# A change to a kernel

A Trainium2 kernel in raw Bass. Each change is traced through the code before it is run; then its result is given, and at the end why.

## The inputs

From the reference program:

~~~python
kernel_name = 'mk_xattn_ffn_d1_seqx_r2_9add9e'
~~~

The reference program's inputs, by name, type and shape:

~~~text
x: float32 [8, 512, 1024]
ctx_2048: float32 [8, 512, 1024]
L0_xattn_time_decay: float32 [1024]
L0_xattn_time_first: float32 [1024]
L0_ffn_Wg: float32 [1024, 4]
L0_ffn_bg: float32 [4]
L0_ffn_W1: float32 [4, 1024, 4096]
L0_ffn_W2: float32 [4, 4096, 1024]
~~~

## The kernel

This version passes the check below. Parts that the changes do not touch are left out, as marked.

~~~python
from contextlib import ExitStack
import concourse.bass as bass
from concourse import mybir
P = 128
F32 = mybir.dt.float32
F32R = mybir.dt.float32r
BF16 = mybir.dt.bfloat16
U32 = mybir.dt.uint32
ALU = mybir.AluOpType
ACT = mybir.ActivationFunctionType
AX_X = mybir.AxisListType.X
LN_EPS = 1e-5
EXP_LN_TABLE = 6
TOPK = 2
def at_least(engine, semaphore, value):
    if isinstance(value, int) and value <= 0:
        return
    engine.wait_ge(semaphore, value)
def token_mixing(nc, x, v, time_decay, time_first, w_gate, b_gate, out, z_dram, logits, ident):
    B, T, C = x.shape
    TT = T // P
    CC = C // P
    E = w_gate.shape[1]
    HALF = 512
    XB = 3
    NOW = 3
    RING = 4
# ... lines 28 to 31 left out
    with ExitStack() as ctx:
        def sb(name, shape, dt=F32):
            return ctx.enter_context(nc.sbuf_tensor(name, shape, dt))
        def ps(name, shape, dt=F32):
            return ctx.enter_context(nc.psum_tensor(name, shape, dt))
        def sem(name):
            return ctx.enter_context(nc.semaphore(name))
# ... lines 39 to 47 left out
        z_t = sb("z_t", [P, 2, CC, P])
        wg_sb = sb("wg_sb", [P, CC, E])
        bg_sb = sb("bg_sb", [P, E])
        td_sb = sb("td_sb", [P, CC])
        tf_sb = sb("tf_sb", [P, CC])
        decay = sb("decay", [P, CC])
        scale_a = sb("scale_a", [P, CC])
        scale_b = sb("scale_b", [P, CC])
        eps = sb("eps", [P, 1])
        two = sb("two", [P, 1])
        bn = sb("bn", [P, 2, TT, 2, 6])
        mv = sb("mv", [P, 2, TT, 2])
        ln_tmp = sb("ln_tmp", [P, 2, 4, TT])
        rstd = sb("rstd", [P, 2, TT])
        shift = sb("shift", [P, 2, TT])
        ps_dn = ps("ps_dn", [P, 2, 2, T])
        ps_y = ps("ps_y", [P, 2, HALF])
        ps_z = ps("ps_z", [P, HALF])
        ps_lg = ps("ps_lg", [P, HALF])
        x_in = [[sem(f"x_in{buf}_{t}") for t in range(TT)] for buf in range(XB)]
        v_in = [[sem(f"v_in{par}_{t}") for t in range(TT)] for par in range(2)]
        x1_out = sem("x1_out")
        z_out = sem("z_out")
        par_in = sem("par_in")
        eps_set = sem("eps_set")
        clipped = sem("clipped")
        dec_exp = sem("dec_exp")
        params_ready = sem("params_ready")
        ident_zero = sem("ident_zero")
        ident_ready = sem("ident_ready")
        bn_done = [sem("bn_in_done"), sem("bn_out_done")]
        mv_ready = [sem("mv_in_ready"), sem("mv_out_ready")]
        log_done = [sem("log_in_done"), sem("log_out_done")]
        seed_ready = [sem("seed_in_ready"), sem("seed_out_ready")]
        refine = sem("refine")
        ln_ready = [sem("ln_in_ready"), sem("ln_out_ready")]
        ek_ready = sem("ek_ready")
        ekv_ready = sem("ekv_ready")
        first_ekv = sem("first_ekv")
# ... lines 87 to 96 left out
        x1_ready = sem("x1_ready")
        z_ready = sem("z_ready")
        zt_ready = sem("zt_ready")
        zt_copied = sem("zt_copied")
        lg_done = sem("lg_done")
# ... lines 102 to 104 left out
        IN, OUT = 0, 1
        def z_buffer(b):
            return ek[:, (B - 1) % 2] if b == B - 1 else z_sb[:]
        def wide(k):
            return x_sb[0:E, B % XB, 0, k * T:(k + 1) * T]
        block = ctx.enter_context(nc.Block())
        @block.sync
        def _(sp):
            with nc.allow_non_contiguous_dma(reason="per-channel parameters, a few KB"):
                sp.dma_start(td_sb[:], time_decay.rearrange("(c p) -> p c", p=P)).then_inc(par_in, 16)
                sp.dma_start(tf_sb[:], time_first.rearrange("(c p) -> p c", p=P)).then_inc(par_in, 16)
            sp.dma_start(wg_sb[:], w_gate.rearrange("(c p) e -> p c e", p=P)).then_inc(par_in, 16)
            sp.dma_start(bg_sb[:], b_gate.unsqueeze(0).to_broadcast([P, E])).then_inc(par_in, 16)
            def load_x(b):
                for t in range(TT):
                    at_least(sp, x1_ready, 2 * TT * (b - XB) + TT + t + 1)
                    sp.dma_start(x_sb[:, b % XB, t], x_dram[b, :, t]).then_inc(x_in[b % XB][t], 16)
            def load_v(b):
                at_least(sp, dn_t_ready, CC * (b - 1))
                for t in range(TT):
                    sp.dma_start(v_sb[:, b % 2, t], v_dram[b, :, t]).then_inc(v_in[b % 2][t], 16)
            def store_x1(b):
                sp.wait_ge(x1_ready, 2 * TT * (b + 1))
                sp.dma_start(out_dram[b], x1_sb[:]).then_inc(x1_out, 16)
            def store_z(b):
                sp.wait_ge(z_ready, TT * (b + 1))
                sp.dma_start(z_out_dram[b], z_buffer(b)).then_inc(z_out, 16)
            load_x(0)
            load_v(0)
            load_x(1)
            for b in range(B):
                if b + 1 < B:
                    load_v(b + 1)
                if b + 2 < B:
                    load_x(b + 2)
                if b:
                    store_x1(b - 1)
                    store_z(b - 1)
            store_x1(B - 1)
            store_z(B - 1)
            sp.wait_ge(x1_out, 16 * B)
            sp.wait_ge(z_out, 16 * B)
        @block.gpsimd
        def _(pool):
            nc.gpsimd.memset(ident[:], 0.0).then_inc(ident_zero, 1)
            pool.wait_ge(ident_zero, 1)
            nc.gpsimd.affine_select(out=ident[:], in_=ident[:], compare_op=ALU.not_equal, fill=1.0, base=0,
                                    pattern=[[-1, P]], channel_multiplier=1).then_inc(ident_ready, 1)
            def weigh_values(b, t):
                pool.wait_ge(ek_ready, TT * b + t + 1)
                pool.wait_ge(v_in[b % 2][t], 16 * (b // 2 + 1))
                nc.gpsimd.tensor_tensor(v_sb[:, b % 2, t], ek[:, b % 2, t], v_sb[:, b % 2, t],
                                        ALU.mult).then_inc(ekv_ready, 1)
            def quotient(b, c):
                pool.wait_ge(recip_ready, CC * b + c + 1)
                nc.gpsimd.tensor_tensor(dn[:, c % RING], dn[:, c % RING],
                                        recip[:, c % 2].unsqueeze(1).to_broadcast([P, 2, T]),
                                        ALU.mult).then_inc(quot_ready, 1)
            def correct(b, c):
                at_least(pool, yt_ready, 2 * TT * (b - 1) + TT * (c // TT + 1))
                pool.wait_ge(factor_ready, CC * b + c + 1)
                nc.gpsimd.tensor_tensor(y_sb[:, c], dn[:, c % RING, 0], dn[:, c % RING, 1],
                                        ALU.mult).then_inc(y_ready, 1)
            for t in range(TT // 2):
                weigh_values(0, t)
            for b in range(B):
                weigh_after = {3: 0, 4: 1, 5: 2, 6: 3} if b == 0 else {0: 0, 2: 1, 4: 2, 6: 3}
                for c in range(CC):
                    quotient(b, c)
                    if b + 1 < B and c in weigh_after:
                        weigh_values(b + 1, weigh_after[c])
                    correct(b, c)
        @block.scalar
        def _(act):
            nc.scalar.add_instruction(mybir.InstLoadActFuncSet(
                act_func_set_id=EXP_LN_TABLE, name=nc.get_next_instruction_name(),
                engine=mybir.EngineType.Activation))
            act.wait_ge(par_in, 64)
            nc.scalar.activation(decay[:], td_sb[:], ACT.Exp).then_inc(dec_exp, 1)
            act.wait_ge(clipped, 2)
            nc.scalar.activation(scale_a[:], scale_a[:], ACT.Exp, scale=-1.0)
            nc.scalar.activation(scale_b[:], scale_b[:], ACT.Exp)
            act.wait_ge(dec_exp, 1)
            nc.scalar.activation(decay[:], decay[:], ACT.Exp, scale=-1.0).then_inc(params_ready, 1)
            act.wait_ge(eps_set, 2)
            def seed(side, b):
                act.wait_ge(mv_ready[side], b + 1)
                nc.scalar.activation(ln_tmp[:, side, 0], mv[:, side, :, 1], ACT.Ln,
                                     bias=eps[:, 0:1]).then_inc(log_done[side], 1)
                act.wait_ge(log_done[side], b + 1)
                nc.scalar.activation(ln_tmp[:, side, 1], ln_tmp[:, side, 0], ACT.Exp,
                                     scale=-0.5).then_inc(seed_ready[side], 1)
            def exp_k(b, t):
                if t == 0:
                    act.wait_ge(ln_ready[IN], b + 1)
                    at_least(act, dn_t_ready, CC * (b - 1))
                nc.scalar.activation(ek[:, b % 2, t], x_sb[:, b % XB, t], ACT.Exp, bias=shift[:, IN, t:t + 1],
                                     scale=rstd[:, IN, t:t + 1]).then_inc(ek_ready, 1)
            def reciprocal(b, c):
                n = CC * b + c
                act.wait_ge(dn_ready, n + 1)
                at_least(act, quot_ready, n - 1)
                nc.scalar.activation(recip[:, c % 2], dn[:, c % RING, 0], ACT.Ln).then_inc(ln_den, 1)
                act.wait_ge(ln_den, n + 1)
                nc.scalar.activation(recip[:, c % 2], recip[:, c % 2], ACT.Exp, scale=-1.0).then_inc(recip_ready, 1)
            def factor(b, c):
                n = CC * b + c
                act.wait_ge(quot_ready, n + 1)
                nc.scalar.activation(dn[:, c % RING, 0], dn[:, c % RING, 0], ACT.Identity, bias=two[:, 0:1],
                                     scale=-1.0).then_inc(factor_ready, 1)
            def copy_z_t(b, i):
                t, h = i // 2, i % 2
                act.wait_ge(zt_ready, CC * b + i + 1)
                at_least(act, lg_done, TT * b + t - 1)
                nc.scalar.copy(z_t[:, t % 2, 4 * h:4 * h + 4].rearrange("p c n -> p (c n)"),
                               ps_z[:]).then_inc(zt_copied, 1)
            def scaled_now(b, c):
                n = CC * b + c
                act.wait_ge(dn_t_ready, n + 1)
                at_least(act, dn_ready, n - NOW + 1)
                nc.scalar.activation(now[:, n % NOW], ps_dn[:, c % 2], ACT.Copy,
                                     scale=scale_b[:, c:c + 1]).then_inc(now_ready, 1)
            def normalise(b, t):
                if t == 0:
                    act.wait_ge(ln_ready[OUT], b + 1)
                    if b != B - 1:
                        at_least(act, z_out, 16 * b)
                        at_least(act, zt_ready, CC * b)
                nc.scalar.activation(z_buffer(b)[:, t], x1_sb[:, t], ACT.Identity, bias=shift[:, OUT, t:t + 1],
                                     scale=rstd[:, OUT, t:t + 1]).then_inc(z_ready, 1)
            def batch(b):
                for c in range(CC):
                    before = (b, c - 1) if c else (b - 1, CC - 1)
                    after = (b, c + 1) if c + 1 < CC else (b + 1, 0)
                    if before[0] >= 0:
                        reciprocal(*before)
                    if c == 4 and b:
                        seed(OUT, b - 1)
                    if c == 6 and b + 2 < B:
                        seed(IN, b + 2)
                    if b == 0 and c == 3:
                        seed(IN, 1)
                    if after[0] < B:
                        scaled_now(*after)
                    if b == 0:
                        if 3 <= c <= 6:
                            exp_k(1, c - 3)
                    elif c < TT and b + 1 < B:
                        exp_k(b + 1, c)
                    if c in (5, 6) and b:
                        normalise(b - 1, 2 * (c - 5))
                    if before[0] >= 0:
                        factor(*before)
                    if c in (5, 6) and b:
                        normalise(b - 1, 2 * (c - 5) + 1)
                    if c in (6, 7) and b and b != B - 1:
                        copy_z_t(b - 1, c - 6)
                    if c <= 5 and b >= 2:
                        copy_z_t(b - 2, c + 2)
            seed(IN, 0)
            for t in range(TT):
                exp_k(0, t)
            scaled_now(0, 0)
            for b in range(B):
                batch(b)
            reciprocal(B - 1, CC - 1)
            factor(B - 1, CC - 1)
            def copy_wide(k):
                act.wait_ge(lg_done, TT * (B - 1 + k))
                nc.scalar.copy(wide(k), ps_dn[0:E, 0, k]).then_inc(wide_copied, 1)
            for i in range(4):
                copy_z_t(B - 2, i)
            seed(OUT, B - 1)
            for t in range(TT):
                copy_z_t(B - 2, 4 + t)
                normalise(B - 1, t)
            for i in range(CC):
                copy_z_t(B - 1, i)
                if i == 1:
                    copy_wide(0)
            copy_wide(1)
        @block.vector
        def _(dve):
            nc.vector.memset(eps[:], LN_EPS).then_inc(eps_set, 1)
            nc.vector.memset(two[:], 2.0).then_inc(eps_set, 1)
            dve.wait_ge(par_in, 64)
            nc.vector.tensor_scalar(scale_a[:], tf_sb[:], 0.0, None, ALU.max).then_inc(clipped, 1)
            nc.vector.tensor_scalar(scale_b[:], tf_sb[:], 0.0, None, ALU.min).then_inc(clipped, 1)
            refined_so_far = [0]
            def stats_of(side, src, t, h):
                nc.vector.bn_stats(bn[:, side, t, h], src[:, t, h * HALF:(h + 1) * HALF]).then_inc(bn_done[side], 1)
            def input_stats(b, h):
                for t in range(TT):
                    if h == 0:
                        dve.wait_ge(x_in[b % XB][t], 16 * (b // XB + 1))
                    stats_of(IN, x_sb[:, b % XB], t, h)
            def aggregate(side, b):
                dve.wait_ge(bn_done[side], 2 * TT * (b + 1))
                for t in range(TT):
                    last = nc.vector.bn_aggr(mv[:, side, t], bn[:, side, t].rearrange("p h s -> p (h s)"))
                last.then_inc(mv_ready[side], 1)
            def refined(side, b):
                base = refined_so_far[0]
                refined_so_far[0] += 3
                s0, sq, fix = (ln_tmp[:, side, k] for k in (1, 2, 3))
                dve.wait_ge(seed_ready[side], b + 1)
                nc.vector.scalar_tensor_tensor(sq, s0, -0.5, s0, ALU.mult, ALU.mult).then_inc(refine, 1)
                dve.wait_ge(refine, base + 1)
                nc.vector.scalar_tensor_tensor(fix, mv[:, side, :, 1], LN_EPS, sq, ALU.add,
                                               ALU.mult).then_inc(refine, 1)
                dve.wait_ge(refine, base + 2)
                at_least(dve, (ek_ready, z_ready)[side], TT * b)
                nc.vector.scalar_tensor_tensor(rstd[:, side], fix, 1.5, s0, ALU.add, ALU.mult).then_inc(refine, 1)
                dve.wait_ge(refine, base + 3)
                nc.vector.scalar_tensor_tensor(shift[:, side], mv[:, side, :, 0], -1.0, rstd[:, side],
                                               ALU.mult, ALU.mult).then_inc(ln_ready[side], 1)
            def scan(b, c):
                n = CC * b + c
                dve.wait_ge(now_ready, n + 1)
                for k in range(2):
                    part = ps_dn[:, c % 2, k]
                    nc.vector.tensor_tensor_scan(part, decay[:, c:c + 1].to_broadcast([P, T]), part,
                                                 0.0, ALU.mult, ALU.add).then_inc(scan_done, 1)
            def combine(b, c):
                n = CC * b + c
                dve.wait_ge(scan_done, 2 * n + 2)
                at_least(dve, y_ready, n - RING + 1)
                nc.vector.tensor_copy(dn[:, c % RING, :, 0:1], ps_dn[:, c % 2, :, 0:1])
                nc.vector.scalar_tensor_tensor(dn[:, c % RING, :, 1:T], ps_dn[:, c % 2, :, 0:T - 1],
                                               scale_a[:, c:c + 1], now[:, n % NOW, :, 1:T], ALU.mult,
                                               ALU.add).then_inc(dn_ready, 1)
            def residual(b, h, t):
                i = TT * h + t
                cols = slice(h * HALF, (h + 1) * HALF)
                if i == 0:
                    at_least(dve, x1_out, 16 * b)
                if h == 0:
                    at_least(dve, z_ready, TT * (b - 1) + t + 1)
                dve.wait_ge(yt_ready, 2 * TT * b + i + 1)
                nc.vector.tensor_tensor(x1_sb[:, t, cols], x_sb[:, b % XB, t, cols], ps_y[:, i % 2],
                                        ALU.add).then_inc(x1_ready, 1)
            def output_stats(b, h):
                for t in range(TT):
                    dve.wait_ge(x1_ready, 2 * TT * b + TT * h + t + 1)
                    stats_of(OUT, x1_sb, t, h)
            def chunk(b, c):
                scan(b, c)
                combine(b, c)
            def batch(b):
                chunk(b, 0)
                if b:
                    output_stats(b - 1, 0)
                chunk(b, 1)
                if b:
                    residual(b - 1, 1, 0)
                    residual(b - 1, 1, 1)
                else:
                    input_stats(1, 0)
                chunk(b, 2)
                if b:
                    residual(b - 1, 1, 2)
                    residual(b - 1, 1, 3)
                else:
                    input_stats(1, 1)
                    aggregate(IN, 1)
                scan(b, 3)
                if b == 0:
                    refined(IN, 1)
                combine(b, 3)
                if b:
                    output_stats(b - 1, 1)
                    aggregate(OUT, b - 1)
                scan(b, 4)
                if b:
                    refined(OUT, b - 1)
                combine(b, 4)
                if b + 2 < B:
                    input_stats(b + 2, 0)
                chunk(b, 5)
                if b + 2 < B:
                    input_stats(b + 2, 1)
                    aggregate(IN, b + 2)
                scan(b, 6)
                if b + 2 < B:
                    refined(IN, b + 2)
                combine(b, 6)
                residual(b, 0, 0)
                residual(b, 0, 1)
                chunk(b, 7)
                residual(b, 0, 2)
                residual(b, 0, 3)
            input_stats(0, 0)
            input_stats(0, 1)
            aggregate(IN, 0)
            refined(IN, 0)
            for t in range(TT // 2, TT):
                dve.wait_ge(ek_ready, t + 1)
                dve.wait_ge(v_in[0][t], 16)
                nc.vector.tensor_tensor(v_sb[:, 0, t], ek[:, 0, t], v_sb[:, 0, t], ALU.mult).then_inc(first_ekv, 1)
            dve.wait_ge(params_ready, 1)
            for b in range(B):
                batch(b)
            output_stats(B - 1, 0)
            for t in range(TT):
                residual(B - 1, 1, t)
            output_stats(B - 1, 1)
            aggregate(OUT, B - 1)
            refined(OUT, B - 1)
            dve.wait_ge(router_done, 2)
            nc.vector.tensor_tensor(logits[:], ps_lg[:, 0:TT * B * E].rearrange("p (n e) -> p e n", e=E),
                                    bg_sb[:].unsqueeze(2).to_broadcast([P, E, TT * B]), ALU.add).then_inc(logits_out, 1)
            dve.wait_ge(logits_out, 1)
        @block.tensor
        def _(pe):
            pe.wait_ge(ident_ready, 1)
            pe.wait_ge(par_in, 64)
            def transpose_z(b, i):
                t, h = i // 2, i % 2
                pe.wait_ge(z_ready, TT * b + t + 1)
                at_least(pe, zt_copied, CC * b + i)
                for c in range(4):
                    last = nc.tensor.transpose(ps_z[:, c * P:(c + 1) * P],
                                               z_buffer(b)[:, t, (4 * h + c) * P:(4 * h + c + 1) * P], ident[:])
                last.then_inc(zt_ready, 1)
            def route(b, t):
                col = E * (TT * b + t)
                for h in range(2):
                    pe.wait_ge(zt_copied, CC * b + 2 * t + h + 1)
                    for c in range(4 * h, 4 * h + 4):
                        last = nc.tensor.matmul(ps_lg[:, col:col + E], z_t[:, t % 2, c], wg_sb[:, c],
                                                start=(c == 0), stop=(c == CC - 1))
                last.then_inc(lg_done, 1)
            def transpose_chunk(b, c):
                n = CC * b + c
                at_least(pe, dn_ready, n - 1)
                if c == 0:
                    pe.wait_ge(ek_ready, TT * (b + 1))
                for k, src in enumerate((ek, v_sb)):
                    if k == 1 and c == 0:
                        pe.wait_ge(ekv_ready, TT * b + TT // 2)
                        if b == 0:
                            pe.wait_ge(first_ekv, TT // 2)
                    for t in range(TT):
                        last = nc.tensor.transpose(ps_dn[:, c % 2, k, t * P:(t + 1) * P],
                                                   src[:, b % 2, t, c * P:(c + 1) * P], ident[:])
                last.then_inc(dn_t_ready, 1)
            def transpose_y(b, h, t):
                i = TT * h + t
                pe.wait_ge(y_ready, CC * b + CC // 2 * (h + 1))
                at_least(pe, x1_ready, 2 * TT * b + i - 1)
                for c in range(4):
                    last = nc.tensor.transpose(ps_y[:, i % 2, c * P:(c + 1) * P],
                                               y_sb[:, 4 * h + c, t * P:(t + 1) * P], ident[:])
                last.then_inc(yt_ready, 1)
            def batch(b):
                for c in range(CC):
                    if c + 1 < CC:
                        transpose_chunk(b, c + 1)
                    elif b + 1 < B:
                        transpose_chunk(b + 1, 0)
                    if b:
                        if c == 0:
                            transpose_y(b - 1, 1, 0)
                            transpose_y(b - 1, 1, 1)
                        if c == 1:
                            transpose_y(b - 1, 1, 2)
                            transpose_y(b - 1, 1, 3)
                    if c == 5:
                        transpose_y(b, 0, 0)
                        transpose_y(b, 0, 1)
                    if c == 6:
                        transpose_y(b, 0, 2)
                        transpose_y(b, 0, 3)
                    if c in (6, 7) and b and b != B - 1:
                        transpose_z(b - 1, c - 6)
                    if c <= 5 and b >= 2:
                        transpose_z(b - 2, c + 2)
                        if c % 2 == 0:
                            route(b - 2, c // 2)
                        if c == 5:
                            route(b - 2, TT - 1)
            transpose_chunk(0, 0)
            for b in range(B):
                batch(b)
            def route_wide(b, t):
                k = b - (B - 2)
                pe.wait_ge(zt_copied, CC * b + 2 * t + 2)
                for c in range(CC):
                    last = nc.tensor.matmul(ps_dn[0:E, 0, k, t * P:(t + 1) * P], wg_sb[:, c], z_t[:, t % 2, c],
                                            start=(c == 0), stop=(c == CC - 1))
                last.then_inc(lg_done, 1)
            def logits_back(k):
                pe.wait_ge(wide_copied, k + 1)
                for t in range(TT):
                    col = E * (TT * (B - 2 + k) + t)
                    last = nc.tensor.transpose(ps_lg[:, col:col + E], wide(k)[:, t * P:(t + 1) * P],
                                               ident[0:E, 0:E])
                last.then_inc(router_done, 1)
# ... lines 503 to 519 left out
def feed_forward(nc, w1, w2, z_dram, out_rows, logits, ident):
    E, D, H = w1.shape
    N = z_dram.shape[0]
    NT = N // P
    CAP = N // E
    ST = CAP // P
    KD = D // P
    HALF = 512
    DH = D // HALF
    BLOCKS = 2
    GROUPS = H // (P * BLOCKS)
    NB = GROUPS * BLOCKS
    TILES = ST * DH
    BITS = 3
    DIGIT = 1 << BITS
    ROUNDS = 30 // BITS
    LIMBS = 5
    w1_v = w1.rearrange("e (k p) (g n) -> e g p k n", p=P, n=P * BLOCKS)
    w2_v = w2.rearrange("e (g b p) n -> e g p b n", p=P, b=BLOCKS)
    with ExitStack() as ctx:
        def sb(name, shape, dt=F32, stack=ctx):
            return stack.enter_context(nc.sbuf_tensor(name, shape, dt))
        def ps(name, shape, dt=F32):
            return ctx.enter_context(nc.psum_tensor(name, shape, dt))
        def sem(name):
            return ctx.enter_context(nc.semaphore(name))
# ... lines 546 to 588 left out
        before = sb("before", [P, P], BF16, scratch)
# ... lines 590 to 594 left out
        ps_h = ps("ps_h", [P, 2, CAP])
        ps_y = ps("ps_y2", [P, 2, HALF])
        ps_x = ps("ps_x", [P, 2, HALF])
        w1_in, w2_in = sem("w1_in"), sem("w2_in")
        w1_hi_done, w1_lo_done = sem("w1_hi_done"), sem("w1_lo_done")
        w2_hi_done, w2_lo_done = sem("w2_hi_done"), sem("w2_lo_done")
        step = sem("step")
        const_done = sem("const_done")
        score_ready = sem("score_ready")
# ... lines 604 to 626 left out
        def over_groups(engine, body):
            body(0, 0)
            body(1, 1)
            with engine.Fori(2, GROUPS - 2, 2) as i:
                body(i, 0)
                body(i + 1, 1)
            body(GROUPS - 2, 0)
            body(GROUPS - 1, 1)
        def first_rows(s):
            assert CAP == D and ST == 4 * BLOCKS
            part = (h_hi, h_lo)[s // 4]
            return part[:, s // 2 % 2, s % 2].bitcast(F32)
        def x_bank(e, s, h):
            if isinstance(e, int) and e == 0 and s % 2:
                return ps_h[:, 0, h * HALF:(h + 1) * HALF]
            return ps_x[:, h]
        def hot_operands(e):
            return (iota_f[:].unsqueeze(1).to_broadcast([P, NT, P]),
                    slot_f[:, 0, e].unsqueeze(2).to_broadcast([P, NT, P]))
        block = ctx.enter_context(nc.Block())
        @block.sync
        def _(sp):
            def load(e, g):
                done = NB * e + BLOCKS * g
                at_least(sp, w1_hi_done, done)
                at_least(sp, w1_lo_done, done)
                sp.dma_start(w1_raw[:], w1_v[e, g]).then_inc(w1_in, 16)
                at_least(sp, w2_hi_done, done)
                at_least(sp, w2_lo_done, done)
                sp.dma_start(w2_raw[:], w2_v[e, g]).then_inc(w2_in, 16)
            load(0, 0)
            with sp.Fori(1, GROUPS) as g:
                load(0, g)
            with sp.Fori(1, E) as e:
                with sp.Fori(0, GROUPS) as g:
                    load(e, g)
        @block.gpsimd
        def _(pool):
            nc.gpsimd.iota(iota_u[:], [[1, P]], base=0, channel_multiplier=0).then_inc(const_done, 1)
            nc.gpsimd.iota(part_u[:], [[1, 1]], base=0, channel_multiplier=1).then_inc(const_done, 1)
            nc.gpsimd.iota(digits[:], [[1, DIGIT]], base=0, channel_multiplier=0).then_inc(const_done, 1)
            nc.gpsimd.memset(ones[:], 1.0).then_inc(const_done, 1)
            pool.wait_ge(const_done, 4)
            nc.gpsimd.affine_select(out=before[:], in_=ones[:], compare_op=ALU.is_gt, fill=0.0, base=0,
                                    pattern=[[1, P]], channel_multiplier=-1).then_inc(const_done, 1)
            pool.wait_ge(const_done, 5)
            nc.gpsimd.tensor_copy(iota_f[:], iota_u[:])
            pool.wait_ge(score_ready, 1)
            nc.gpsimd.tensor_copy(limbs[:, 0], score[:]).then_inc(limb_step, 1)
            pool.wait_ge(limb_step, 1)
            nc.gpsimd.tensor_tensor(rest[:, 0], score[:], limbs[:, 0], ALU.subtract).then_inc(limb_step, 1)
            pool.wait_ge(limb_step, 2)
            nc.gpsimd.tensor_copy(limbs[:, 1], rest[:, 0]).then_inc(limb_step, 1)
            pool.wait_ge(limb_step, 3)
            nc.gpsimd.tensor_tensor(rest[:, 1], rest[:, 0], limbs[:, 1], ALU.subtract).then_inc(limb_step, 1)
            pool.wait_ge(limb_step, 4)
            nc.gpsimd.tensor_copy(limbs[:, 2], rest[:, 1]).then_inc(limb_step, 1)
            def gather(e, s):
                n = ST * e + s
                at_least(pool, x_t_ready, 2 * (n - 1))
                nc.gpsimd.indirect_dma_start(
                    x_raw[:, s % 2], None, z_dram,
                    bass.IndirectOffsetOnAxis(ap=index[:, e, s:s + 1], axis=0)).then_inc(x_raw_in[s % 2], 16)
            def scatter(e, s):
                pool.wait_ge(y_added, 2 + TILES * (GROUPS * e + GROUPS - 1) + DH * (s + 1))
                nc.gpsimd.indirect_dma_start(
                    out_rows, bass.IndirectOffsetOnAxis(ap=index[:, e, s:s + 1], axis=0),
                    acc[:, s], None, compute_op=ALU.add).then_inc(scattered, 16)
            pool.wait_ge(index_ready, 1)
            for s in range(ST):
                nc.gpsimd.indirect_dma_start(
                    first_rows(s), None, z_dram,
                    bass.IndirectOffsetOnAxis(ap=index[:, 0, s:s + 1], axis=0)).then_inc(first_in[s], 16)
            pool.wait_ge(index_ready, E)
            for e in range(E):
                at_least(pool, scattered, 16 * ST * e)
                pool.sem_inc(acc_free, 1)
                if e + 1 < E:
                    gather(e + 1, 0)
                    gather(e + 1, 1)
                for s in range(ST):
                    if e + 1 < E and s + 2 < ST:
                        gather(e + 1, s + 2)
                    scatter(e, s)
            pool.wait_ge(scattered, 16 * ST * E)
        @block.scalar
        def _(act):
            def split_w1(n, b):
                act.wait_ge(w1_in, 8 * (n - b) + 16)
                at_least(act, h_mm_done, n)
                nc.scalar.copy(w1_hi[:, b], w1_raw[:, :, b * P:(b + 1) * P]).then_inc(w1_hi_done, 1)
            def split_w2(n, b, par):
                act.wait_ge(w2_in, 8 * (n - b) + 16)
                nc.scalar.copy(w2_hi[:, par, b], w2_raw[:, b]).then_inc(w2_hi_done, 1)
            def split_x(e, s):
                for h in range(2):
                    act.wait_ge(x_t_ready, 2 * ST * e + 2 * s + h + 1)
                    nc.scalar.copy(x_hi[:, 4 * h:4 * h + 4, s * P:(s + 1) * P],
                                   x_bank(e, s, h).rearrange("p (k n) -> p k n", n=P)).then_inc(x_hi_done, 1)
            def expert(e):
                last_expert = isinstance(e, int) and e == E - 1
                def group(g, par):
                    for b in range(BLOCKS):
                        n = NB * e + BLOCKS * g + b
                        if not (last_expert and isinstance(g, int) and g == GROUPS - 1 and b == BLOCKS - 1):
                            split_w1(n + 1, 1 - b)
                        act.wait_ge(h_mm_done, n + 2)
                        act.wait_ge(h_lo_done, n + 1)
                        nc.scalar.activation(h_sb[:], ps_h[:, b], ACT.Gelu).then_inc(gelu_done, 1)
                        split_w2(n, b, par)
                        act.wait_ge(gelu_done, n + 1)
                        nc.scalar.copy(h_hi[:, par, b], h_sb[:]).then_inc(h_hi_done, 1)
                over_groups(act, group)
            act.wait_ge(exp_in, 1)
            nc.scalar.activation(expd[:], t0[:], ACT.Exp).then_inc(expd_ready, 1)
            split_w1(0, 0)
            for s in range(ST):
                split_x(0, s)
            def expert_and_next(e):
                expert(e)
                for s in range(ST):
                    split_x(e + 1, s)
            expert_and_next(0)
            with act.Fori(1, E - 1) as e:
                expert_and_next(e)
            expert(E - 1)
        @block.vector
        def _(dve):
            made = [0]
            def then(instruction):
                made[0] += 1
                instruction.then_inc(step, 1)
                dve.wait_ge(step, made[0])
            def tt(o, a, b, op):
                return nc.vector.tensor_tensor(o, a, b, op)
# ... lines 762 to 791 left out
            SEARCH = 5
            base = made[0]
            cut_f, cand_f = cut[:].bitcast(F32), cand[:].bitcast(F32)
            with dve.Fori(0, ROUNDS) as i:
                done = base + SEARCH * i
                dve.wait_ge(step, done)
                tt(cand[:], cut[:].unsqueeze(2).to_broadcast([P, E, DIGIT]),
                   digits[:].unsqueeze(1).to_broadcast([P, E, DIGIT]), ALU.bitwise_or).then_inc(step, 1)
                dve.wait_ge(step, done + 1)
                tt(over[:], score[:].unsqueeze(2).to_broadcast([P, E, DIGIT - 1, NT]),
                   cand_f[:, :, 1:].unsqueeze(3).to_broadcast([P, E, DIGIT - 1, NT]), ALU.is_ge).then_inc(step, 1)
                dve.wait_ge(step, done + 2)
                with nc.allow_low_precision(reason="counts up to 32 are exact in bfloat16"):
                    nc.vector.tensor_reduce(counts[:], over[:], AX_X, ALU.add).then_inc(counts_ready, 1)
                nc.vector.tensor_scalar(digits[:], digits[:], BITS, None, ALU.logical_shift_right).then_inc(step, 1)
                dve.wait_ge(step, done + 3)
                dve.wait_ge(counted, i + 1)
                nc.vector.scalar_tensor_tensor(
                    cand_f[:, :, 1:], ps_x[:, 0, 0:E * (DIGIT - 1)].rearrange("p (e d) -> p e d", e=E),
                    float(CAP) - 0.5, cand_f[:, :, 1:], ALU.is_ge, ALU.mult).then_inc(step, 1)
                dve.wait_ge(step, done + 4)
                nc.vector.tensor_reduce(cut_f, cand_f, AX_X, ALU.max).then_inc(step, 1)
            made[0] = base + SEARCH * ROUNDS
            dve.wait_ge(step, made[0])
            cut_b = cut_f.unsqueeze(2).to_broadcast([P, E, NT])
            tt(masks[:, 0], score[:], cut_b, ALU.is_gt)
            then(tt(masks[:, 1], score[:], cut_b, ALU.is_equal))
            nc.vector.engine_nop().then_inc(masks_ready, 1)
            EN = E * NT
# ... lines 821 to 845 left out
            def one_hot(e):
                at_least(dve, slots_ready, e - 1)
                if e == 0:
                    dve.wait_ge(limb_step, 5)
                then(tt(token_hot[:, e % 2], *hot_operands(e), ALU.is_equal))
# ... lines 851 to 860 left out
            def read_lists(e):
                dve.wait_ge(slots_ready, e + 1)
                then(nc.vector.tensor_copy(picked[:].rearrange("p l s -> p (l s)"), ps_y[:, e % 2, 0:LIMBS * ST]))
                nc.vector.tensor_scalar(tok_f[:, 0], picked[:, 0], float(P), None, ALU.mult)
                then(tt(tok_f[:, 1], picked[:, 2], picked[:, 3], ALU.add))
                then(tt(index[:, e], tok_f[:, 0], picked[:, 1], ALU.add))
                nc.vector.engine_nop().then_inc(index_ready, 1)
                then(tt(weight[:, e], tok_f[:, 1], picked[:, 4], ALU.add))
            def split_w1(n, b):
                dve.wait_ge(w1_hi_done, n + 1)
                tt(w1_lo[:, b], w1_raw[:, :, b * P:(b + 1) * P], w1_hi[:, b].bitcast(F32),
                   ALU.subtract).then_inc(w1_lo_done, 1)
            def split_w2(n, b, par, half):
                cols = slice(half * HALF, (half + 1) * HALF)
                if half == 0:
                    dve.wait_ge(w2_hi_done, n + 1)
                low = tt(w2_lo[:, par, b, cols], w2_raw[:, b, cols], w2_hi[:, par, b, cols].bitcast(F32), ALU.subtract)
                if half == 1:
                    low.then_inc(w2_lo_done, 1)
            def split_h(n, b, par, half):
                cols = slice(half * HALF, (half + 1) * HALF)
                if half == 0:
                    dve.wait_ge(h_hi_done, n + 1)
                low = tt(h_lo[:, par, b, cols], h_sb[:, cols], h_hi[:, par, b, cols].bitcast(F32), ALU.subtract)
                if half == 1:
                    low.then_inc(h_lo_done, 1)
            def split_x(e, s):
                for h in range(2):
                    dve.wait_ge(x_hi_done, 2 * ST * e + 2 * s + h + 1)
                    cols = slice(s * P, (s + 1) * P)
                    tt(x_lo[:, 4 * h:4 * h + 4, cols], x_bank(e, s, h).rearrange("p (k n) -> p k n", n=P),
                       x_hi[:, 4 * h:4 * h + 4, cols].bitcast(F32), ALU.subtract).then_inc(x_lo_done, 1)
            def add_y(e, g, tile):
                s, dh = tile // DH, tile % DH
                a = acc[:, s, dh * HALF:(dh + 1) * HALF]
                if isinstance(g, int) and g == 0:
# ... lines 897 to 899 left out
                    nc.vector.tensor_scalar(a, ps_y[:, tile % 2], weight_now[:, s:s + 1], None,
                                            ALU.mult).then_inc(y_added, 1)
                    return
                dve.wait_ge(y_mm_done, TILES * (GROUPS * e + g) + tile + 1)
                nc.vector.scalar_tensor_tensor(a, ps_y[:, tile % 2], weight_now[:, s:s + 1], a, ALU.mult,
                                               ALU.add).then_inc(y_added, 1)
            def expert(e):
                last_expert = isinstance(e, int) and e == E - 1
# ... lines 908 to 947 left out
            def take_weights(e):
                if not (isinstance(e, int) and e == 0):
                    dve.wait_ge(y_added, 2 + TILES * GROUPS * e)
                nc.vector.tensor_copy(weight_now[:], weight[:, e]).then_inc(weight_set, 1)
                dve.wait_ge(weight_set, e + 1)
            def expert_and_next(e):
                take_weights(e)
                expert(e)
                for s in range(ST):
                    split_x(e + 1, s)
                    for dh in range(DH):
                        add_y(e, GROUPS - 1, DH * s + dh)
# ... lines 960 to 977 left out
            def lists(e):
                pe.wait_ge(hot_ready, e + 1)
                at_least(pe, index_ready, e - 1)
                for j in range(NT):
                    last = nc.tensor.matmul(ps_y[:, e % 2, 0:LIMBS * ST], token_hot[:, e % 2, j],
                                            payload[:, j].rearrange("p l s -> p (l s)"),
                                            start=(j == 0), stop=(j == NT - 1))
                last.then_inc(slots_ready, 1)
# ... lines 986 to 999 left out
            def product(out, hi_lo_l, hi_lo_r, k, count, first, stop):
                (lh, ll), (rh, rl) = hi_lo_l, hi_lo_r
                nc.tensor.matmul(out, lh, rh, start=first, stop=False)
                nc.tensor.matmul(out, lh, rl, start=False, stop=False)
                return nc.tensor.matmul(out, ll, rh, start=False, stop=stop)
            def hidden(e, g, b):
                n = NB * e + BLOCKS * g + b
                pe.wait_ge(w1_hi_done, n + 1)
                pe.wait_ge(w1_lo_done, n + 1)
                for half in range(2):
                    cols = slice(half * HALF, (half + 1) * HALF)
                    for k in range(KD):
                        last = product(ps_h[:, b, cols], (w1_hi[:, b, k], w1_lo[:, b, k]),
                                       (x_hi[:, k, cols], x_lo[:, k, cols]), k, KD, k == 0, k == KD - 1)
                last.then_inc(h_mm_done, 1)
# ... lines 1015 to 1030 left out
                def group(g, par):
                    for b in range(BLOCKS):
                        hidden(e, g, b)
                        if isinstance(g, int) and g == 0 and isinstance(e, int) and e == 0:
                            lists(2 + b)
                        if not (isinstance(g, int) and g == 0):
                            for tile in range(b * TILES // 2, (b + 1) * TILES // 2):
                                outputs(e, g - 1, 1 - par, tile)
# ... lines 1039 to 1045 left out
            def expert_and_next(e):
                expert(e)
                for s in range(ST):
                    transpose_x(e + 1, s)
                    for dh in range(DH):
                        outputs(e, GROUPS - 1, (GROUPS - 1) % 2, DH * s + dh)
# ... lines 1052 to 1057 left out
def build(nc, x, ctx_2048, L0_xattn_time_decay, L0_xattn_time_first, L0_ffn_Wg, L0_ffn_bg, L0_ffn_W1, L0_ffn_W2, out):
    B, T, C = x.shape
    E = L0_ffn_Wg.shape[1]
    z_dram = nc.dram_tensor("z_rows", (B * T, C), F32, kind="Internal").ap()
    with nc.sbuf_tensor("logits", [P, E, B * T // P], F32) as logits, nc.sbuf_tensor("ident", [P, P], F32) as ident:
        token_mixing(nc, x, ctx_2048, L0_xattn_time_decay, L0_xattn_time_first, L0_ffn_Wg, L0_ffn_bg, out, z_dram,
                     logits, ident)
        feed_forward(nc, L0_ffn_W1, L0_ffn_W2, z_dram, out.rearrange("b t c -> (b t) c"), logits, ident)
_INS = ['x', 'ctx_2048', 'L0_xattn_time_decay', 'L0_xattn_time_first', 'L0_ffn_Wg', 'L0_ffn_bg', 'L0_ffn_W1',
        'L0_ffn_W2']
def kernel(**inputs):
# ... lines 1069 to 1074 left out
    for name in _INS:
        a = _np.ascontiguousarray(inputs[name])
        arrays[f"in_{name}_dram"] = a
        args.append(nc.dram_tensor(f"in_{name}_dram", a.shape, _mybir.dt.from_np(a.dtype), kind="ExternalInput").ap())
    out = nc.dram_tensor("out_0_dram", inputs["x"].shape, _mybir.dt.float32, kind="ExternalOutput").ap()
# ... lines 1080 to 1083 left out
~~~

## The check

Each version is built for the chip and then run in the instruction-level simulator with its race detector on. The run must end, and the outputs must be finite and agree with the reference within bounds. A version can fail by a data race, a semaphore race, a deadlock, NaN or inf, wrong values, a read of memory that it has not written, or a refusal by the build. The simulator fills memory that was never written with NaN and refuses most reads of bytes that still belong to an earlier tile. The race detector takes semaphore waits and drains, with what follows from them, as order. Queue order serves between TensorE's matmuls and transposes, except in the row-tile case below; on another engine it does not order a compute instruction's write after an earlier compute instruction's read, whatever the distance. It also counts as data races, when nothing orders them, two engines on one PSUM bank and 32-partition quadrant, reads included; two matmuls from different row tiles of one tiling mode into one bank and quadrant; and two Pool instructions in which different Q7 cores both read or both write the same 16 partitions, the cores being counted from each operand's start partition. A wait on an engine's compute instruction covers its earlier compute instructions. Most reads of SBUF or PSUM bytes last written under another tensor's name are refused, padding included.

## Change 1, to the kernel above

~~~diff
--- before.py
+++ after.py
@@ -57,13 +57,15 @@
         two = sb("two", [P, 1])
         bn = sb("bn", [P, 2, TT, 2, 6])
         mv = sb("mv", [P, 2, TT, 2])
-        ln_tmp = sb("ln_tmp", [P, 2, 4, TT])
+        ln_log = sb("ln_log", [P, 2, TT])
+        ln_fix = sb("ln_fix", [P, 2, TT])
         rstd = sb("rstd", [P, 2, TT])
         shift = sb("shift", [P, 2, TT])
         ps_dn = ps("ps_dn", [P, 2, 2, T])
         ps_y = ps("ps_y", [P, 2, HALF])
         ps_z = ps("ps_z", [P, HALF])
         ps_lg = ps("ps_lg", [P, HALF])
+        ps_ln = ps_lg[:, HALF // 2:HALF // 2 + 6 * TT].rearrange("p (s k t) -> p s k t", s=2, k=3)
         x_in = [[sem(f"x_in{buf}_{t}") for t in range(TT)] for buf in range(XB)]
         v_in = [[sem(f"v_in{par}_{t}") for t in range(TT)] for par in range(2)]
         x1_out = sem("x1_out")
@@ -168,7 +170,7 @@
             for t in range(TT // 2):
                 weigh_values(0, t)
             for b in range(B):
-                weigh_after = {3: 0, 4: 1, 5: 2, 6: 3} if b == 0 else {0: 0, 2: 1, 4: 2, 6: 3}
+                weigh_after = {2: 0, 3: 1, 4: 2, 5: 3} if b == 0 else {0: 0, 2: 1, 3: 2, 5: 3}
                 for c in range(CC):
                     quotient(b, c)
                     if b + 1 < B and c in weigh_after:
@@ -189,10 +191,10 @@
             act.wait_ge(eps_set, 2)
             def seed(side, b):
                 act.wait_ge(mv_ready[side], b + 1)
-                nc.scalar.activation(ln_tmp[:, side, 0], mv[:, side, :, 1], ACT.Ln,
+                nc.scalar.activation(ln_log[:, side], mv[:, side, :, 1], ACT.Ln,
                                      bias=eps[:, 0:1]).then_inc(log_done[side], 1)
                 act.wait_ge(log_done[side], b + 1)
-                nc.scalar.activation(ln_tmp[:, side, 1], ln_tmp[:, side, 0], ACT.Exp,
+                nc.scalar.activation(ps_ln[:, side, 0], ln_log[:, side], ACT.Exp,
                                      scale=-0.5).then_inc(seed_ready[side], 1)
             def exp_k(b, t):
                 if t == 0:
@@ -229,7 +231,8 @@
                     act.wait_ge(ln_ready[OUT], b + 1)
                     if b != B - 1:
                         at_least(act, z_out, 16 * b)
-                        at_least(act, zt_ready, CC * b)
+                if b != B - 1:
+                    at_least(act, zt_ready, CC * (b - 1) + 2 * t + 2)
                 nc.scalar.activation(z_buffer(b)[:, t], x1_sb[:, t], ACT.Identity, bias=shift[:, OUT, t:t + 1],
                                      scale=rstd[:, OUT, t:t + 1]).then_inc(z_ready, 1)
             def batch(b):
@@ -238,29 +241,29 @@
                     after = (b, c + 1) if c + 1 < CC else (b + 1, 0)
                     if before[0] >= 0:
                         reciprocal(*before)
-                    if c == 4 and b:
+                    if c == 5 and b:
                         seed(OUT, b - 1)
-                    if c == 6 and b + 2 < B:
+                    if c == 7 and b + 2 < B:
                         seed(IN, b + 2)
-                    if b == 0 and c == 3:
+                    if b == 0 and c == 2:
                         seed(IN, 1)
                     if after[0] < B:
                         scaled_now(*after)
                     if b == 0:
-                        if 3 <= c <= 6:
-                            exp_k(1, c - 3)
+                        if 2 <= c <= 5:
+                            exp_k(1, c - 2)
                     elif c < TT and b + 1 < B:
                         exp_k(b + 1, c)
-                    if c in (5, 6) and b:
-                        normalise(b - 1, 2 * (c - 5))
+                    if c in (6, 7) and b:
+                        normalise(b - 1, 2 * (c - 6))
                     if before[0] >= 0:
                         factor(*before)
-                    if c in (5, 6) and b:
-                        normalise(b - 1, 2 * (c - 5) + 1)
-                    if c in (6, 7) and b and b != B - 1:
-                        copy_z_t(b - 1, c - 6)
-                    if c <= 5 and b >= 2:
-                        copy_z_t(b - 2, c + 2)
+                    if c in (6, 7) and b:
+                        normalise(b - 1, 2 * (c - 6) + 1)
+                    if c == 7 and b and b != B - 1:
+                        copy_z_t(b - 1, 0)
+                    if c <= 6 and b >= 2:
+                        copy_z_t(b - 2, c + 1)
             seed(IN, 0)
             for t in range(TT):
                 exp_k(0, t)
@@ -306,17 +309,19 @@
             def refined(side, b):
                 base = refined_so_far[0]
                 refined_so_far[0] += 3
-                s0, sq, fix = (ln_tmp[:, side, k] for k in (1, 2, 3))
+                seed, square, again = (ps_ln[:, side, k] for k in range(3))
+                mean, var = mv[:, side, :, 0], mv[:, side, :, 1]
                 dve.wait_ge(seed_ready[side], b + 1)
-                nc.vector.scalar_tensor_tensor(sq, s0, -0.5, s0, ALU.mult, ALU.mult).then_inc(refine, 1)
+                nc.vector.scalar_tensor_tensor(square, seed, -0.5, seed, ALU.mult, ALU.mult).then_inc(refine, 1)
                 dve.wait_ge(refine, base + 1)
-                nc.vector.scalar_tensor_tensor(fix, mv[:, side, :, 1], LN_EPS, sq, ALU.add,
+                nc.vector.scalar_tensor_tensor(ln_fix[:, side], var, LN_EPS, square, ALU.add,
                                                ALU.mult).then_inc(refine, 1)
                 dve.wait_ge(refine, base + 2)
                 at_least(dve, (ek_ready, z_ready)[side], TT * b)
-                nc.vector.scalar_tensor_tensor(rstd[:, side], fix, 1.5, s0, ALU.add, ALU.mult).then_inc(refine, 1)
+                nc.vector.scalar_tensor_tensor(again, ln_fix[:, side], 1.5, seed, ALU.add, ALU.mult).then_inc(refine, 1)
+                nc.vector.scalar_tensor_tensor(rstd[:, side], ln_fix[:, side], 1.5, seed, ALU.add, ALU.mult)
                 dve.wait_ge(refine, base + 3)
-                nc.vector.scalar_tensor_tensor(shift[:, side], mv[:, side, :, 0], -1.0, rstd[:, side],
+                nc.vector.scalar_tensor_tensor(shift[:, side], mean, -1.0, again,
                                                ALU.mult, ALU.mult).then_inc(ln_ready[side], 1)
             def scan(b, c):
                 n = CC * b + c
@@ -353,46 +358,47 @@
             def batch(b):
                 chunk(b, 0)
                 if b:
+                    residual(b - 1, 0, 2)
+                    residual(b - 1, 0, 3)
+                else:
+                    input_stats(1, 0)
+                chunk(b, 1)
+                if b:
                     output_stats(b - 1, 0)
-                chunk(b, 1)
+                else:
+                    input_stats(1, 1)
+                    aggregate(IN, 1)
+                scan(b, 2)
+                if b == 0:
+                    refined(IN, 1)
+                combine(b, 2)
                 if b:
                     residual(b - 1, 1, 0)
                     residual(b - 1, 1, 1)
-                else:
-                    input_stats(1, 0)
-                chunk(b, 2)
+                chunk(b, 3)
                 if b:
                     residual(b - 1, 1, 2)
                     residual(b - 1, 1, 3)
-                else:
-                    input_stats(1, 1)
-                    aggregate(IN, 1)
-                scan(b, 3)
-                if b == 0:
-                    refined(IN, 1)
-                combine(b, 3)
+                chunk(b, 4)
                 if b:
                     output_stats(b - 1, 1)
                     aggregate(OUT, b - 1)
-                scan(b, 4)
+                scan(b, 5)
                 if b:
                     refined(OUT, b - 1)
-                combine(b, 4)
+                combine(b, 5)
                 if b + 2 < B:
                     input_stats(b + 2, 0)
-                chunk(b, 5)
+                chunk(b, 6)
                 if b + 2 < B:
                     input_stats(b + 2, 1)
                     aggregate(IN, b + 2)
-                scan(b, 6)
+                scan(b, 7)
                 if b + 2 < B:
                     refined(IN, b + 2)
-                combine(b, 6)
+                combine(b, 7)
                 residual(b, 0, 0)
                 residual(b, 0, 1)
-                chunk(b, 7)
-                residual(b, 0, 2)
-                residual(b, 0, 3)
             input_stats(0, 0)
             input_stats(0, 1)
             aggregate(IN, 0)
@@ -404,6 +410,8 @@
             dve.wait_ge(params_ready, 1)
             for b in range(B):
                 batch(b)
+            residual(B - 1, 0, 2)
+            residual(B - 1, 0, 3)
             output_stats(B - 1, 0)
             for t in range(TT):
                 residual(B - 1, 1, t)
@@ -462,27 +470,18 @@
                         transpose_chunk(b, c + 1)
                     elif b + 1 < B:
                         transpose_chunk(b + 1, 0)
-                    if b:
-                        if c == 0:
-                            transpose_y(b - 1, 1, 0)
-                            transpose_y(b - 1, 1, 1)
-                        if c == 1:
-                            transpose_y(b - 1, 1, 2)
-                            transpose_y(b - 1, 1, 3)
-                    if c == 5:
-                        transpose_y(b, 0, 0)
-                        transpose_y(b, 0, 1)
-                    if c == 6:
-                        transpose_y(b, 0, 2)
-                        transpose_y(b, 0, 3)
-                    if c in (6, 7) and b and b != B - 1:
-                        transpose_z(b - 1, c - 6)
-                    if c <= 5 and b >= 2:
-                        transpose_z(b - 2, c + 2)
+                    if c == 7 and b and b != B - 1:
+                        transpose_z(b - 1, 0)
+                    if c <= 6 and b >= 2:
+                        transpose_z(b - 2, c + 1)
                         if c % 2 == 0:
                             route(b - 2, c // 2)
-                        if c == 5:
-                            route(b - 2, TT - 1)
+                    if c in (1, 2) and b:
+                        transpose_y(b - 1, 1, 2 * (c - 1))
+                        transpose_y(b - 1, 1, 2 * (c - 1) + 1)
+                    if c in (6, 7):
+                        transpose_y(b, 0, 2 * (c - 6))
+                        transpose_y(b, 0, 2 * (c - 6) + 1)
             transpose_chunk(0, 0)
             for b in range(B):
                 batch(b)
~~~

### Trace

1. The diff, hunk by hunk.
 - Allocations: `ln_tmp` goes. `ln_log` and `ln_fix` arrive in SBUF. `ps_ln` is a view of `ps_lg` at columns 256 to 279.
 - Pool: `weigh_after` moves to {2,3,4,5} for b = 0 and {0,2,3,5} for later batches.
 - `seed`: the Ln goes to `ln_log`, the Exp to `ps_ln[:, side, 0]`.
 - `normalise`: the `zt_ready` wait is now per t, `CC * (b - 1) + 2 * t + 2`.
 - ACT `batch`: OUT seed at c = 5, IN seed at c = 7 (for b = 0 also one at c = 2). `normalise` is at 6 and 7; `copy_z_t` is shifted by one chunk.
 - `refined`: square and `again` are in PSUM, `ln_fix` and `rstd` in SBUF.
 - DVE `batch`: residuals and statistics move later, and two residuals move into the next batch.
 - PE `batch`: `transpose_z`, `route` and `transpose_y` are re-placed.

2. Sizes. `counts up to 32` gives NT = 32, and HALF = 512 with TT = 4 gives T = 512, so B = 8. CAP = D = 1024 gives E = 4. The logits use TT*B*E = 128 columns of `ps_lg`, and `ps_ln` begins at 256. Columns do not overlap, and 280 fit in the bank. The whole of `ps_lg` is one 2 KiB bank, so `ps_ln` and the logits share bank and quadrants.

3. Does `route`'s `start=(c == 0)` damage the seeds? The Trainium skill's PSUM page says that the flag clears written-bits across the bank and leaves data alone. ACT and DVE only overwrite and read. The values survive, and each logit group finishes its own columns before the next starts. Values close here.

4. Who writes before each read? `ln_log` is written by Ln and read after `log_done`. `ps_ln` seed is read after `seed_ready`. Square is read after `refine` base+1, `ln_fix` after base+2, `again` after base+3. `rstd` is written without its own increment, but the later `shift` carries `ln_ready`, which covers earlier instructions. Three refine increments still match `refined_so_far += 3`. `ps_ln` is fp32, legal for ACT and DVE writes.

5. Operand legality in `refined`: `scalar_tensor_tensor(square, seed, -0.5, seed, ...)` names two tensor inputs, both in PSUM. The skill's PSUM page allows VectorE one tensor input from PSUM, and says the second reads as zeros with no error. The other new instructions take one each: `var` with `square`, `ln_fix` with `seed`, `mean` with `again`. So square would be 0 on the chip, or a builder check might refuse it. Whether the builder has that check is not shown. This stays an open fault.

6. Bank use across engines. PE at batch b >= 2 and chunk c issues `transpose_chunk(b, c+1)`, `transpose_z(b-2, c+1)`, then at even c `route(b-2, c//2)`, then `transpose_y`. Take b = 2, c = 4: `transpose_chunk(2,5)`, `transpose_z(0,5)`, `route(0,2)`. The second half of that route waits `zt_copied >= 6`, which ACT's `copy_z_t(0,5)` supplies at the end of its c = 4.

7. ACT then enters c = 5: `reciprocal(2,4)`, `seed(OUT,1)`, and only afterwards `scaled_now(2,6)`. Does anything before the seed imply `lg_done = 3`? `reciprocal(2,4)` waits `dn_ready >= 21`. DVE's `combine(2,4)` rests on `scaled_now(2,4)`, hence on `transpose_chunk(2,4)`, issued by PE at c = 3. The last `scaled_now` before the seed is (2,5), needing `dn_t_ready >= 22`, raised before `route(0,2)`.

8. The seed waits `mv_ready[OUT] >= 2`. That comes from `aggregate(OUT,1)`, behind the residuals of batch 1 half 1, behind `transpose_y(1,1,3)`. PE issues it at c = 2, before c = 4. Pool's `yt_ready` waits reach no further. `copy_z_t(0,5)` has t = 2 and waits `lg_done >= 1`, route 0 only. No chain reaches `route(0,2)`.

9. The reverse: could the route be ordered before the seed starts by finishing first, or held until after it? Its waits are `zt_copied` 5 and 6, both from ACT copies before the seed. So PE writes columns 32 to 35 of `ps_lg` while ACT may write `ps_ln` in the same bank and quadrants. Nothing orders the pair. DVE's `refined(OUT,1)` after `scan(2,5)` adds only `seed_ready`, and is likewise unordered with that route.

10. Further instances. At c = 6, `route(0,3)` follows `copy_z_t(0,7)`; at c = 7 `seed(IN,4)` waits `mv_ready[IN]`, from statistics and chunk (2,6), and nothing after that route. For b = 0 and 1 no route runs, so the first exposure is b = 2. At b = 7 the OUT seed repeats the pattern with `route(5,2)`.

11. Could the new schedule deadlock? At b = 2, c = 6, `normalise(1,0)` needs `zt_ready >= 2`, i.e. `transpose_z(0,1)` at PE c = 0; for t = 3 it needs 8, i.e. `transpose_z(0,7)` at PE c = 6, whose `zt_copied >= 7` comes from ACT c = 5. This closes. PE `transpose_y(2,0,0)` at c = 6 needs `y_ready` for four chunks, long available. `transpose_y(2,0,2)` at c = 7 needs `x1_ready` of residual (2,0,0), done after `combine(2,7)`; transposes for chunk (3,0) precede it on PE. DVE's deferred residual finds it next batch. No cycle appears.

12. X reuse: `load_x(b+2)` waits on all 2*TT residuals of batch b-1, so deferring two of them keeps the release. DVE reaches `input_stats(b+2, 0)` after those residuals, at chunks 0 to 3. It closes.

13. Weighing. Two faults stand. The unordered PE and ACT use of `ps_lg`'s bank is present from batch 2 whatever the timing, by the printed waits. The double PSUM input would come first only if the build checks it; otherwise it shows as values, after the race. The forecast is a data race on the shared PSUM bank, with a build refusal as the main alternative.

Verdict before the run: it fails with a data race (chance of passing: 6 in 100).

### Result

The version was refused by the build.

~~~text
AssertionError: scalar_tensor_tensor: in0 and in1 cannot both be in PSUM; an instruction reads at most one non-scalar input from PSUM (copy one to SBUF first)
  line 1062, in build: token_mixing(nc, x, ctx_2048, L0_xattn_time_decay, L0_xattn_time_first, L0_ffn_Wg, L0_ffn_bg, out, z_dram,
  line 289, in token_mixing: @block.vector
  line 405, in _: refined(IN, 0)
  line 315, in refined: nc.vector.scalar_tensor_tensor(square, seed, -0.5, seed, ALU.mult, ALU.mult).then_inc(refine, 1)
~~~

## Trying a fix

Step 5 found it: line 315's in0 and in1 are both `seed`, a view of `ps_lg`; line 405 reaches it first through `refined(IN, 0)`. Changing `ps_ln`'s allocation, rather than adding a copy, also removes steps 6 to 10's bank sharing; all eight PSUM banks are allocated.

~~~diff
--- before.py
+++ after.py
@@ -66,5 +66,5 @@
         ps_z = ps("ps_z", [P, HALF])
         ps_lg = ps("ps_lg", [P, HALF])
-        ps_ln = ps_lg[:, HALF // 2:HALF // 2 + 6 * TT].rearrange("p (s k t) -> p s k t", s=2, k=3)
+        ps_ln = sb("ps_ln", [P, 2, 3, TT])
         x_in = [[sem(f"x_in{buf}_{t}") for t in range(TT)] for buf in range(XB)]
         v_in = [[sem(f"v_in{par}_{t}") for t in range(TT)] for par in range(2)]
~~~

With `ps_ln` in SBUF, `refined` names no PSUM operand and `route` no longer shares a bank with ACT or with DVE's `refined`. The scratch takes 96 bytes per partition; with `ln_log` and `ln_fix` that is 160 against the former 128. Reuse stays ordered through `mv_ready` and `seed_ready`, and the moved residuals and transposes recount without a cycle. The remaining risk is a second fault in the new schedule or in left-out lines, so a pass is likely. Chance of passing: 85 in 100.

The patched version passed the check.

The pass confirms that the change's new order of chunks, residuals and transposes holds once `ps_ln` is a tensor of its own; the patched version was not run on a chip. The patch cures the fault. It gives up the PSUM placement of seed, square and `again`. `route` still shares its bank with DVE's last read, that of the logits in `ps_lg`, but that read waits for `router_done`. An SBUF copy of the seed for the square alone would end the refusal but leave the shared bank. No run tested that sharing alone.

## Why change 1 failed

VectorE takes at most one tensor input from PSUM, as the Trainium skill's PSUM page states, and naming the same bytes twice still makes two inputs. The builder asserts this as it emits the instruction, so no schedule plays a part. Before the change the square also read `s0` twice, but from `ln_tmp`, an SBUF tensor, which kept it legal.

On a chip. The build refuses this version, so no program exists and nothing reaches a chip.

The trace in hindsight. Step 5 found the exact line and rule, then left it with "Whether the builder has that check is not shown." Step 13 ranked it below the bank race, to "come first only if the build checks it". The check's own text lists "a refusal by the build" among the ways to fail, and both operands' memories are fixed where the instruction is written, so a refusal precedes any run.

The second fault, steps 6 to 10, holds on a recount, except for step 9's columns: `route(0, 2)` has `col` = 4 * 2, so it writes columns 8 to 11, not 32 to 35, of the same bank. At b = 2, ACT's `seed(OUT, 1)` waits for nothing after `route(0, 2)`, and that route waits for nothing after the seed. That race was not run, since the build stopped first. The patched version does not have it: `ps_ln` is an SBUF tensor, so no seed touches the bank of `ps_lg`. The pass also bears out steps 11 and 12, which found no deadlock in the new schedule. Step 1's "residuals and statistics move later" does not hold for b = 0, where `input_stats(1, 0)` moves from after chunk 1 to after chunk 0; the forecast did not rest on it.

To carry over. When a change moves a tensor from SBUF to PSUM, check each VectorE instruction that reads it for two non-scalar PSUM inputs, one tensor named twice included. Rank such a fault in a `scalar_tensor_tensor` above any race, because this builder refuses it while emitting the instruction.
